# A change to a kernel

A Trainium2 kernel in raw Bass. Each change is traced through the code before it is run; then its result is given, and at the end why.

## The inputs

From the reference program:

~~~python
kernel_name = 'mk_gps_d1_gnn_r32_7ec29e'
~~~

The reference program's inputs, by name, type and shape:

~~~text
x: float32 [3125, 256]
src: int32 [50000]
dst: int32 [50000]
L0_gnn_W_self: float32 [256, 256]
L0_gnn_W_neigh: float32 [256, 256]
L0_mix_kln_weight: float32 [8, 1, 32]
L0_mix_kln_bias: float32 [8, 1, 32]
L0_mix_vln_weight: float32 [8, 1, 32]
L0_mix_vln_bias: float32 [8, 1, 32]
L0_ffn_gate_w: float32 [256, 16]
L0_ffn_gate_b: float32 [16]
L0_ffn_w1: float32 [16, 256, 512]
L0_ffn_w2: float32 [16, 256, 512]
L0_ffn_w3: float32 [16, 512, 256]
~~~

## The kernel

This version passes the check below. Parts that the changes do not touch are left out, as marked.

~~~python
from contextlib import ExitStack
import concourse.bass as bass
from concourse import mybir
F32 = mybir.dt.float32
F16 = mybir.dt.float16
I32 = mybir.dt.int32
U32 = mybir.dt.uint32
ALU = mybir.AluOpType
ACT = mybir.ActivationFunctionType
AX = mybir.AxisListType.X
ds = bass.ds
P = 128
# ... lines 13 to 16 left out
WSCALE = 32.0
def build(nc, x, src, dst, w_self, w_neigh, kln_w, kln_b, vln_w, vln_b,
          gate_w, gate_b, w1, w2, w3, out):
    N, D = x.shape
    TP = 125
    NT = N // TP
    BT = 5
    NB = NT // BT
# ... lines 25 to 30 stand in the diff
    HK = HID // P
    MAXT = 64
    RING = 4
    WPIECE = KC * HID
    WROW = 6 * WPIECE
    assert NT * TP == N and NG * GC * TP == NEDGE and (2 * N + NE * (P - 1)) // P <= MAXT
    hs_dram = nc.dram_tensor("h_sparse_pairs", (N, 2 * D), F16, kind="Internal").ap()
    y_dram = nc.dram_tensor("y_pairs", (N, 2 * D), F16, kind="Internal").ap()
    w_dram = nc.dram_tensor("expert_weight_pairs", (NE, P, WROW), F16, kind="Internal").ap()
    o_dram = nc.dram_tensor("expert_rows", (2 * N + MAXT * P, D), F32, kind="Internal").ap()
    with ExitStack() as ctx:
        def sb(name, shape, dt):
            return ctx.enter_context(nc.sbuf_tensor(name, shape, dt))
        def sem(name):
            return ctx.enter_context(nc.semaphore(name))
        x_sb = sb("x_sb", [TP, NT, D], F32)
        XN, ACC = NT * D, NT * (D + 1)
        arena = sb("arena", [P, XN + ACC], F32)
        xn = arena[0:TP, 0:XN].rearrange("p (t d) -> p t d", t=NT)
        acc = arena[0:TP, XN:XN + ACC].rearrange("p (t d) -> p t d", t=NT)
        wring = arena[:, 0:RING * WROW // 2].bitcast(F16)
        obuf = arena[0:TP, 0:2 * BT * 2 * D].rearrange("p (b t d) -> p b t d", b=2, t=BT)
        wn = sb("wn", [P, KC, D], F32)
        wmix = sb("wmix", [P, KC, D], F32)
        gw = sb("gw", [P, KC, NE], F32)
        ident = sb("ident", [P, P], F32)
        ident16 = sb("ident16", [P, P], F16)
        earlier = sb("earlier", [P, P], F32)
        earlier16 = sb("earlier16", [P, P], F16)
        ones = sb("ones", [P, P], F32)
        ones16 = sb("ones16", [P, P], F16)
        zeros = sb("zeros", [1, 512], F32)
        headmask = sb("headmask", [P, P], F32)
        iota = sb("iota", [TP, N], F32)
        thr = sb("thr", [P, NT - 1], F32)
        iota_tok = sb("iota_tok", [TP, NT, 2], F32)
        iota_slot = sb("iota_slot", [P, MAXT], F32)
        upto = sb("upto", [TP, NE, NE], F32)
        rows = sb("rows", [1, 2 * D + NE], F32)
# ... lines 70 to 87 stand in the diff
        mv = sb("mv", [TP, BT, 2], F32)
        ve = sb("ve", [TP, BT], F32)
        sd = sb("sd", [TP, BT], F32)
        rc = sb("rc", [TP, BT], F32)
        max8 = sb("max8", [TP, BT, 8], F32)
        zc = sb("zc", [TP, NH, HC], F32)
        sq = sb("sq", [TP, NH, HC], F32)
        z = sb("z", [TP, KC, P + 1], F32)
        hm = sb("hm", [TP, NH], F32)
        hv = sb("hv", [TP, NH], F32)
        hsd = sb("hsd", [TP, NH], F32)
        hr = sb("hr", [TP, NH], F32)
        kv1 = sb("kv1", [P, P], F32)
        kv2 = sb("kv2", [P, P], F32)
        xst = sb("xst", [TP, D], F32)
# ... lines 103 to 108 stand in the diff
        pick = sb("pick", [TP, NT, 2], F32)
        gap = sb("gap", [TP, NT], F32)
        wk = sb("wk", [TP, NT, 2], F32)
        ohe = sb("ohe", [TP, 2, NT, NE], F32)
        mask16 = sb("mask16", [TP, NT, NE], F16)
# ... lines 114 to 118 left out
        ends = sb("ends", [TP, NE], F32)
        starts = sb("starts", [TP, NE], F32)
        slot = sb("slot", [TP, NT, 2], F32)
        slot_i = sb("slot_i", [TP, NT, 2], I32)
# ... lines 123 to 131 stand in the diff
        tok = sb("tok", [P, MAXT], F32)
        tok_i = sb("tok_i", [P, MAXT], I32)
        tok_s = sb("tok_s", [P, MAXT], I32)
        wslot = sb("wslot", [P, MAXT], F32)
        eot = sb("eot", [1, MAXT], F32)
        ecmp = sb("ecmp", [1, MAXT, NE - 1], F32)
        tab_e = sb("tab_e", [1, MAXT], I32)
        tab_r = sb("tab_r", [1, MAXT], I32)
        tab_end = sb("tab_end", [1, NE + 2], I32)
        now_tok = sb("now_tok", [P, 2], I32)
        now_dst = sb("now_dst", [P, 2], I32)
        xg = sb("xg", [P, 2, 2 * D], F16)
        xT = sb("xT", [P, 2, 2 * KC, P], F16)
        act1 = wl[:, :].rearrange("p (b h) -> p b h", b=2)
        hid = wp[:, :, :].rearrange("p a n -> p (a n)").bitcast(F32).rearrange("p (b h) -> p b h", b=2)
        hT = sb("hT", [P, 2, 2, HID], F16)
        orow = sb("orow", [P, 2, D], F32)
        bank = [ctx.enter_context(nc.psum_tensor(f"bank{i}", [P, 512], F32)) for i in range(8)]
# ... lines 150 to 156 stand in the diff
        ps_pos = bank[4][0:TP, 0:NT * NE].rearrange("p (t e) -> p t e", t=NT)
        ps_cnt = bank[5][0:TP, 0:NE]
        ps_inv = bank[6][:, 0:2 * MAXT].rearrange("p (a s) -> p a s", a=2)
        ps_xT = [bank[0], bank[1]]
        ps_1 = [bank[2], bank[3]]
        ps_2 = [bank[4], bank[5]]
        ps_o = [bank[6], bank[7]]
# ... lines 164 to 170 left out
        s_cnt = sem("s_cnt")
# ... lines 172 to 183 left out
        s_mm = sem("s_mm")
        s_h = sem("s_h")
        s_sparse = sem("s_sparse")
        s_hi = sem("s_hi")
# ... lines 188 to 198 stand in the diff
        s_hsd = sem("s_hsd")
        s_z = sem("s_z")
        s_gram = sem("s_gram")
        s_kv = sem("s_kv")
        s_xst = sem("s_xst")
        s_xsTp = sem("s_xsTp")
# ... lines 205 to 214 stand in the diff
        s_y = sem("s_y")
        s_T2 = sem("s_T2")
        s_T2c = sem("s_T2c")
        s_lg = sem("s_lg")
# ... lines 219 to 249 left out
        def rows_of(dram, i):
            return dram.rearrange("(b t p) d -> b p t d", t=BT, p=TP)[i]
        def rows_dyn(dram, i):
            return dram.rearrange("(b t p) d -> p b t d", t=BT, p=TP)[:, ds(i, 1), :, :].rearrange(
# ... lines 254 to 266 stand in the diff
            sp.dma_start(e_i[:, 0, :], src.rearrange("(g e) -> g e", g=NG)).then_inc(s_edges, 16)
            sp.dma_start(e_i[:, 1, :], dst.rearrange("(g e) -> g e", g=NG)).then_inc(s_edges, 16)
            for i in range(1, NB):
                sp.wait_ge(s_x, 16 * i)
                sp.dma_start(x_sb[:, BT * i:BT * (i + 1), :], rows_of(x, i)).then_inc(s_x, 16)
            sp.dma_start(wmix[:, :, :], w_self.rearrange("(c p) n -> p c n", p=P)).then_inc(s_small, 16)
# ... lines 273 to 276 left out
            with nc.allow_non_contiguous_dma("512 channel weights"):
                for a, v in enumerate((kln_w, kln_b)):
                    sp.dma_start(kcol[:, a, :], v.rearrange("(c h) a d -> (h a d) c", c=KC)).then_inc(s_small, 16)
# ... lines 280 to 302 stand in the diff
                sp.dma_start(wring[:, e * WROW:(e + 1) * WROW], w_dram[e]).then_inc(s_we, 16)
                sp.wait_ge(s_we, 16 * (e + 1))
            sp.wait_ge(s_etab, 1)
            with nc.sync.Fori(RING, NE) as e:
                done = sp.value_load(tab_end[0:1, ds(e - RING, 1)], min_val=1, max_val=MAXT)
                sp.wait_ge(s_C, done)
                sp.nop(nofuse=True)
                sp.dma_start(wring[:, ds((e % RING) * WROW, WROW)],
                             w_dram[ds(e, 1), :, :].rearrange("a p n -> (a p) n")).then_inc(s_we, 16)
                sp.wait_ge(s_we, 16 * e + 16)
                sp.nop(nofuse=True)
            last_pair = sp.value_load(tab_end[0:1, NE:NE + 1], min_val=NE // 2 - 1, max_val=MAXT // 2 - 1)
# ... lines 315 to 318 left out
            for i in range(NB):
# ... lines 320 to 323 left out
        def _(pool):
            pool.sem_inc(s_lo5, 1)
            pool.sem_inc(s_lo2, 1)
# ... lines 327 to 347 left out
            g.affine_select(out=upto[:, :, :], in_=ones[0:TP, 0:1].unsqueeze(2).to_broadcast([TP, NE, NE]),
# ... lines 349 to 351 left out
            g.affine_select(out=headmask[:, :].rearrange("p (h d) -> p h d", d=HC),
                            in_=headmask[:, :].rearrange("p (h d) -> p h d", d=HC),
                            compare_op=ALU.is_ge, fill=0.0, base=HC - 1, pattern=[[HC, P // HC], [0, HC]],
# ... lines 355 to 357 left out
            def keep_xn(i):
                pool.wait_ge(s_y5, BT * i + BT)
                g.tensor_copy(xn[:, ds(BT * i, BT), :], y5[:, :, :]).then_inc(s_y5copied, 1)
            def low_halves(i, full, ready, signal):
                pool.wait_ge(ready, i + 1)
                g.tensor_tensor(pair5[:, :, 0:D], full[:, :, :], pair5[:, :, D:2 * D], ALU.subtract).then_inc(signal, 1)
            keep_xn(0)
            with g.Fori(0, NB - 1) as i:
                keep_xn(i + 1)
                low_halves(i, hsp5, s_hi, s_lo5)
# ... lines 368 to 375 stand in the diff
                                             bass.IndirectOffsetOnAxis(now_src[:, k:k + 1], 0)).then_inc(s_msg[k], 16)
            with g.Fori(0, NB) as i:
                low_halves(i, y5, s_hi2, s_lo2)
            wide = [TP, 2 * BT, MAXT]
            with g.Fori(0, NB) as i:
                pool.wait_ge(s_ohhi, i + 1)
                g.tensor_tensor(oh_val[:, :, 1, :], oh_hi[:, :, :],
                                wk[:, ds(BT * i, BT), :].rearrange("p t k -> p (t k)").unsqueeze(2).to_broadcast(wide),
                                ALU.mult).then_inc(s_ohw, 1)
            pool.wait_ge(s_etab, 1)
            pool.wait_ge(s_pairs2, 16 * (NB + 1))
# ... lines 387 to 407 left out
        def _(act):
            a = nc.scalar
            act.sem_inc(s_o, 2)
            def roots(i, ready, signal):
                act.wait_ge(ready, i + 1)
                a.activation(sd[:, :], ve[:, :], ACT.Sqrt).then_inc(signal, 1)
            def copy_T(i, k, ready, signal):
                act.wait_ge(ready, BT * i + k + 1)
                a.copy(yT[:, k, :, :], ps_T[k % 2]).then_inc(signal, 1)
            def high_halves(i, full, ready, stored, signal):
                act.wait_ge(ready, i + 1)
                act.wait_ge(stored, 16 * i + 16)
                a.copy(pair5[:, :, D:2 * D], full[:, :, :]).then_inc(signal, 1)
            def copy_h(i, k):
                act.wait_ge(s_mm, BT * i + k + 1)
                a.copy(acc[:, ds(BT * i + k, 1), 0:D].rearrange("p a d -> p (a d)"),
                       ps_h[k % 2][0:TP, 0:D]).then_inc(s_h, 1)
# ... lines 425 to 432 left out
            with a.Fori(0, NB - 1) as i:
                block_1(i + 1)
                high_halves(i, hsp5, s_sparse, s_pairs, s_hi)
            high_halves(NB - 1, hsp5, s_sparse, s_pairs, s_hi)
            for m, t in enumerate((srcT, dstT)):
                for k in range(GC):
                    act.wait_ge(s_eT, GC * (m + 1))
                    a.copy(t[:, :, k], ps_edge[0:TP, 128 * k:128 * k + NG] if m == 0 else
                           bank[3][0:TP, 128 * k:128 * k + NG]).then_inc(s_eTc, 1)
            act.wait_ge(s_eTc, 2 * GC)
            act.wait_ge(s_tabp, 1)
            a.copy(tab[0:1, 0:228], bank[2][0:1, 0:228]).then_inc(s_tab, 1)
            act.wait_ge(s_rowp, 2)
# ... lines 446 to 476 stand in the diff
                    copy_T(i, k, s_T2, s_T2c)
                act.wait_ge(s_pairs2, 16 * i + 16)
                a.copy(pair5[:, :, D:2 * D], y5[:, :, :]).then_inc(s_hi2, 1)
            act.wait_ge(s_gap, NB)
            a.activation(wk[:, :, 1], gap[:, :], ACT.Exp).then_inc(s_exp, 1)
            def index_in(r, b):
                a.copy(now_tok[:, b:b + 1], tok_s[:, ds(2 * r + b, 1)]).then_inc(s_now, 1)
            def silu(r, b):
                j = 2 * r + b
                act.wait_ge(s_h1, j + 1)
                a.activation(act1[:, b, :], ps_1[b][:, :], ACT.Silu, scale=1.0 / WSCALE).then_inc(s_silu, 1)
            def hid_high(r, b):
                act.wait_ge(s_hid, 2 * r + b + 1)
                a.copy(hT[:, b, 0, :], hid[:, b, :]).then_inc(s_hhi, 1)
            def rows_out(r, b, first=False):
                j = 2 * r + b
                if not first:
                    act.wait_ge(s_sc[b], 16 * r)
                a.copy(now_dst[:, b:b + 1], tok_i[:, ds(j, 1)])
                act.wait_ge(s_C, j + 1)
                a.activation(orow[:, b, :], ps_o[b][:, 0:D], ACT.Copy, scale=wslot[:, ds(j, 1)])
# ... lines 498 to 524 left out
            act.wait_ge(s_out, 16 * NB)
        @block.vector
        def _(dve):
            v = nc.vector
            def normalise(i, signal_var, wait_sd, signal_y):
# ... lines 530 to 536 left out
                v.tensor_scalar(ve[:, :], mv[:, :, 1], LN_EPS, None, ALU.add).then_inc(signal_var, 1)
# ... lines 538 to 543 left out
                for k in range(BT):
                    v.tensor_scalar(y5[:, k, :], x_sb[:, ds(BT * i + k, 1), :].rearrange("p a d -> p (a d)"),
                                    mv[:, k, 0:1], rc[:, k:k + 1], ALU.subtract, ALU.mult).then_inc(signal_y, 1)
# ... lines 547 to 553 left out
            def sparse(i):
# ... lines 555 to 558 left out
                for _ in range(TOPK // 8):
                    for k in range(BT):
                        v.max(max8[:, k, :], rep5[:, k, :])
                    dve.drain()
                    for k in range(BT):
                        v.match_replace(rep5[:, k, :], max8[:, k, :], rep5[:, k, :], TAKEN)
                    dve.drain()
                dve.wait_ge(s_lo5, i + 1)
                v.scalar_tensor_tensor(hsp5[:, :, :], rep5[:, :, :], TAKEN, acc[:, ds(BT * i, BT), 0:D],
                                       ALU.is_equal, ALU.mult).then_inc(s_sparse, 1)
# ... lines 569 to 571 left out
            v.tensor_copy(ident16[:, :], ident[:, :])
            v.tensor_copy(ones16[:, :], ones[:, :])
            v.tensor_copy(earlier16[:, :], earlier[:, :]).then_inc(s_consts2, 1)
            dve.wait_ge(s_ef, 1)
            v.tensor_reduce(lohi[:, 0:1], e_f[:, 1, :], AX, ALU.min)
            v.tensor_reduce(lohi[:, 1:2], e_f[:, 1, :], AX, ALU.max)
            dve.drain()
            for a_ in range(2):
                v.tensor_scalar(cmp[:, :], thr[0:NG, :], float(TP), lohi[:, a_:a_ + 1], ALU.mult, ALU.is_le)
# ... lines 581 to 589 stand in the diff
                dve.wait_ge(s_y5copied, i + 1)
                normalise(i + 1, s_var, s_sd, s_y5)
                sparse(i)
# ... lines 593 to 616 stand in the diff
                dve.drain()
                v.tensor_tensor(zc[:, :, :], heads, hm[:, :].unsqueeze(2).to_broadcast([TP, NH, HC]),
                                ALU.subtract).then_inc(s_zc, 1)
            def spread(t):
                dve.wait_ge(s_sq, t + 1)
                v.tensor_reduce(hv[:, :], sq[:, :, :], AX, ALU.add)
                dve.drain()
                v.tensor_scalar(hv[:, :], hv[:, :], 1.0 / (HC - 1), 1e-30, ALU.mult, ALU.max).then_inc(s_hv, 1)
            def scale(t):
                dve.wait_ge(s_hsd, t + 1)
                root_step(hv, hsd, hr)
                v.tensor_scalar(hsd[:, :], hr[:, :], 0.5, MIX_EPS, ALU.mult, ALU.add)
                dve.drain()
                v.reciprocal(hr[:, :], hsd[:, :])
                dve.drain()
                dve.wait_ge(s_gram, t + 1)
                v.tensor_tensor(z[:, :, 0:P].rearrange("p c (h d) -> p c h d", d=HC),
                                zc[:, :, :].rearrange("p (c h) d -> p c h d", c=KC),
                                hr[:, :].rearrange("p (c h) -> p c h", c=KC).unsqueeze(3).to_broadcast(
                                    [TP, KC, NH // KC, HC]), ALU.mult).then_inc(s_z, 1)
            def finish_kv():
                dve.wait_ge(s_gram, NT + 1)
                dve.wait_ge(s_small, 7 * 16)
                dve.wait_ge(s_row, 2)
                for c in range(KC):
                    vw = rowsb[:, c * P:(c + 1) * P]
                    vb = rowsb[:, D + c * P:D + (c + 1) * P]
                    v.tensor_scalar(kv2[:, :], vb, ps_gram[:, c, P:P + 1], None, ALU.mult)
                    v.tensor_tensor(kv1[:, :], ps_gram[:, c, 0:P], vw, ALU.mult)
                    dve.drain()
                    v.tensor_tensor(kv1[:, :], kv1[:, :], kv2[:, :], ALU.add)
                    dve.drain()
                    v.tensor_scalar(kv1[:, :], kv1[:, :], kcol[:, 0, c:c + 1], None, ALU.mult)
                    v.tensor_tensor(kv2[:, :], ps_srow[:, c, :], vw, ALU.mult)
                    dve.drain()
                    v.scalar_tensor_tensor(kv2[:, :], vb, float(N), kv2[:, :], ALU.mult, ALU.add)
                    dve.drain()
                    v.scalar_tensor_tensor(kv1[:, :], kv2[:, :], kcol[:, 1, c:c + 1], kv1[:, :], ALU.mult, ALU.add)
                    dve.drain()
                    v.tensor_tensor(kv1[:, :], kv1[:, :], headmask[:, :], ALU.mult)
                    dve.drain()
                    v.scalar_tensor_tensor(kv1[:, :], kv1[:, :], 1.0 / N, ident[:, :], ALU.mult, ALU.add)
                    dve.drain()
# ... lines 660 to 694 stand in the diff
            v.reciprocal(gap[:, :], rdeg[:, :])
            dve.drain()
            v.tensor_copy(rdeg[:, :], gap[:, :])
            dve.drain()
            dve.wait_ge(s_y5copied, NB)
            with v.Fori(0, NB) as i:
                for k in range(BT):
                    row = x_sb[:, ds(BT * i + k, 1), :].rearrange("p a d -> p (a d)")
                    v.scalar_tensor_tensor(row, acc[:, ds(BT * i + k, 1), 0:D].rearrange("p a d -> p (a d)"),
                                           rdeg[:, ds(BT * i + k, 1)], row, ALU.mult, ALU.add)
# ... lines 705 to 707 left out
                for k in range(BT):
                    dve.wait_ge(s_lg, BT * i + k + 1)
                    v.tensor_tensor(lg5[:, k, :], ps_h[k % 2][0:TP, 0:NE], rowsb[0:TP, 2 * D:], ALU.add).then_inc(s_lgc, 1)
# ... lines 711 to 725 left out
            v.tensor_tensor(mask16[:, :, :], ohe[:, 0, :, :], ohe[:, 1, :, :], ALU.add).then_inc(s_mask, 1)
# ... lines 727 to 766 left out
            with v.Fori(0, NB) as i:
# ... lines 768 to 770 left out
                v.tensor_tensor(oh_hi[:, :, :], iota[:, 0:MAXT].unsqueeze(1).to_broadcast([TP, 2 * BT, MAXT]),
                                spread_out(slot_hi).to_broadcast([TP, 2 * BT, MAXT]), ALU.is_equal).then_inc(s_ohhi, 1)
# ... lines 773 to 790 left out
            dve.wait_ge(s_invp, NB + 1)
# ... lines 792 to 805 left out
            def rows_T(r, b):
                dve.wait_ge(s_xTp, 2 * r + b + 3)
                v.tensor_copy(xT[:, b, :, :], ps_xT[b][:, 0:2 * P].bitcast(F16).rearrange(
                    "p (a m) -> p a m", a=2 * KC)).then_inc(s_xT, 1)
            def gated(r, b):
# ... lines 811 to 813 left out
                v.scalar_tensor_tensor(hid[:, b, :], ps_2[b][:, :], 1.0 / WSCALE, act1[:, b, :], ALU.mult,
                                       ALU.mult).then_inc(s_hid, 1)
            def hid_low(r, b):
                dve.wait_ge(s_hhi, 2 * r + b + 1)
                v.tensor_tensor(hT[:, b, 1, :], hid[:, b, :], hT[:, b, 0, :], ALU.subtract).then_inc(s_hlo, 1)
# ... lines 819 to 824 left out
            with v.Fori(0, last_pair) as r:
# ... lines 826 to 833 left out
            for i in range(NB):
                dve.wait_ge(s_ol[i % 2], 16 * (i // 2 + 1))
                for k in range(2):
                    last = v.tensor_tensor(x_sb[:, BT * i:BT * (i + 1), :], x_sb[:, BT * i:BT * (i + 1), :],
                                           obuf[:, i % 2, :, k * D:(k + 1) * D], ALU.add)
                    if k == 0:
                        dve.drain()
                last.then_inc(s_fin, 1)
# ... lines 842 to 848 stand in the diff
            def turn(i, k, ready, copied):
                pe.wait_ge(ready, BT * i + k + 1)
                for c in range(KC):
                    mm = t_.transpose(ps_T[k % 2][:, c, :], y5[:, k, c * P:(c + 1) * P], ident[0:TP, 0:TP])
                return mm
            def tile_product(i, k, w, width, copied):
                pe.wait_ge(copied, BT * i + k + 1)
                for c in range(KC):
                    mm = t_.matmul(ps_h[k % 2][0:TP, 0:width], yT[:, k, c, :], w[:, c, :],
                                   start=(c == 0), stop=(c == KC - 1))
                return mm
# ... lines 860 to 871 left out
            with t_.Fori(1, NB) as i:
# ... lines 873 to 876 left out
            for m in range(2):
                for k in range(GC):
                    t_.transpose((ps_edge if m == 0 else bank[3])[0:TP, 128 * k:128 * k + NG],
                                 e_f[:, m, k * TP:(k + 1) * TP], ident[0:NG, 0:NG]).then_inc(s_eT, 1)
            pe.wait_ge(s_cnt, 1)
            t_.matmul(bank[2][0:1, 0:128], lohi[:, 3:4], earlier[0:NG, :], start=True, stop=True)
            t_.matmul(bank[2][0:1, 128:228], lohi[:, 2:3], ident[0:NG, 0:NG], start=True, stop=True).then_inc(s_tabp, 1)
            pe.wait_ge(s_small, 7 * 16)
            t_.matmul(bank[0][:, :], ones[0:1, :], rows[:, 0:512], start=True, stop=True).then_inc(s_rowp, 1)
            t_.matmul(bank[1][:, 0:2 * D + NE - 512], ones[0:1, :], rows[:, 512:], start=True, stop=True).then_inc(s_rowp, 1)
            t_.matmul(ps_gram.rearrange("p c m -> p (c m)"), ones[0:1, :], zeros[:, 0:KC * (P + 1)], start=True,
# ... lines 888 to 939 stand in the diff
                block_products(i, s_y, s_T2, s_T2c, gw, NE, s_lg, s_lgc)
            pe.wait_ge(s_mask, 1)
            flat = ps_pos.rearrange("p t e -> p (t e)")
            t_.matmul(flat, earlier16[0:TP, 0:TP], mask16[:, :, :].rearrange("p t e -> p (t e)"), start=True,
                      stop=False, skip_group_check=True)
            for t in range(NT - 1):
                t_.matmul(ps_pos[:, t + 1:NT, :], ones16[0:TP, 0:TP],
                          mask16[:, t:t + 1, :].to_broadcast([TP, NT - 1 - t, NE]), start=False, stop=(t == NT - 2),
                          skip_group_check=True)
            for t in range(NT):
                mm = t_.matmul(ps_cnt, ones16[0:TP, 0:TP], mask16[:, t, :], start=(t == 0), stop=(t == NT - 1))
            mm.then_inc(s_pos, 1)
            t_.matmul(bank[6][:, 0:2 * MAXT], ones[0:1, :], zeros[:, 0:2 * MAXT], start=True, stop=True,
                      skip_group_check=True)
            with t_.Fori(0, NB) as i:
                pe.wait_ge(s_ohv, i + 1)
                pe.wait_ge(s_ohw, i + 1)
                for n in range(2 * BT):
                    mm = t_.matmul(bank[6][:, 0:2 * MAXT], oh_lo[:, n, :],
                                   oh_val[:, n, :, :].rearrange("p a s -> p (a s)"), start=False, stop=True,
                                   skip_group_check=True)
                mm.then_inc(s_invp, 1)
            pe.wait_ge(s_etab, 1)
            def turn_rows(r, b):
                pe.wait_ge(s_xg[b], 16 * r + 16)
                view = ps_xT[b][:, 0:2 * P].bitcast(F16).rearrange("p (a m) -> p a m", a=2 * KC)
                for n in range(2 * KC):
                    mm = t_.transpose(view[:, n, :], xg[:, b, n * P:(n + 1) * P], ident16[:, :])
                mm.then_inc(s_xTp, 1)
            def ring_of(j):
                return pe.value_load(tab_r[0:1, ds(j, 1)], min_val=0, max_val=RING - 1)
            def up(r, b):
# ... lines 972 to 976 left out
                for n, (ps, done) in enumerate(((ps_1[b], s_h1), (ps_2[b], s_h2))):
                    for h in range(HK):
                        first = True
                        for c in range(KC):
                            for wpart, xpart in ((0, 1), (0, 0), (1, 1)):
                                at = (2 * n + wpart) * WPIECE + c * HID + h * P
                                mm = t_.matmul(ps[:, h * P:(h + 1) * P], wring[:, ds(off + at, P)],
                                               xT[:, b, KC * xpart + c, :], start=first,
                                               stop=(c == KC - 1 and wpart == 1))
                                first = False
                    mm.then_inc(done, 1)
            def down(r, b):
# ... lines 989 to 992 left out
                first = True
                for h in range(HK):
                    for hpart, wpart in ((0, 0), (0, 1), (1, 0)):
                        at = (4 + wpart) * WPIECE + h * D
                        mm = t_.matmul(ps_o[b][:, 0:D], hT[:, b, hpart, h * P:(h + 1) * P], wring[:, ds(off + at, D)],
                                       start=first, stop=(h == HK - 1 and hpart == 1))
                        first = False
                mm.then_inc(s_C, 1)
# ... lines 1001 to 1029 left out
    for i, (shape, dtype) in enumerate(_OUTS):
# ... lines 1031 to 1036 left out
~~~

## The check

Each version is built for the chip and then run in the instruction-level simulator with its race detector on. The run must end, and the outputs must be finite and agree with the reference within bounds. A version can fail by a data race, a semaphore race, a deadlock, NaN or inf, wrong values, a read of memory that it has not written, or a refusal by the build. The simulator fills memory that was never written with NaN and refuses most reads of bytes that still belong to an earlier tile.

## Change 1, to the kernel above

~~~diff
--- before.py
+++ after.py
@@ -25,6 +25,7 @@
     KC = D // P
     NEDGE = src.shape[0]
     GC = 4
+    GR = 4
     NG = NEDGE // (GC * TP)
     NH, _, HC = kln_w.shape
     NE, _, HID = w1.shape
@@ -70,18 +71,20 @@
         rowsb = sb("rowsb", [P, 2 * D + NE], F32)
         kcol = sb("kcol", [P, 2, KC], F32)
         e_i = sb("e_i", [NG, 2, GC * TP], I32)
-        rep5 = sb("rep5", [TP, BT, D], F32)
+        rep5_all = sb("rep5", [P, BT * D], F32)
+        rep5 = rep5_all[0:TP, :].rearrange("p (t d) -> p t d", t=BT)
         e_f = sb("e_f", [NG, 2, GC * TP], F32)
         srcT = sb("srcT", [TP, NG, GC], F32)
         dstT = sb("dstT", [TP, NG, GC], F32)
         lohi = sb("lohi", [NG, 4], F32)
         cmp = sb("cmp", [NG, NT - 1], F32)
         tab = sb("tab", [1, 256], I32)
-        now_src = sb("now_src", [TP, 2 * GC], I32)
-        msg = sb("msg", [TP, 2 * GC, 2 * D + 2], F16)
-        oh_dst = sb("oh_dst", [TP, GC, TP], F16)
+        now_src = sb("now_src", [TP, GR * GC], I32)
+        msg = sb("msg", [TP, GR * GC, 2 * D + 2], F16)
+        oh_dst = sb("oh_dst", [TP, 3, GC, TP], F16)
         y5 = sb("y5", [TP, BT, D], F32)
-        hsp5 = sb("hsp5", [TP, BT, D], F32)
+        hsp5_all = sb("hsp5", [P, BT * D], F32)
+        hsp5 = hsp5_all[0:TP, :].rearrange("p (t d) -> p t d", t=BT)
         pair5 = sb("pair5", [TP, BT, 2 * D], F16)
         yT = sb("yT", [P, BT, KC, TP], F32)
         stats = sb("stats", [TP, BT, 6], F32)
@@ -103,6 +106,8 @@
         xsT = sb("xsT", [P, KC, TP], F32)
         wl = sb("wl", [P, WPIECE], F32)
         wp = sb("wp", [P, 2, WPIECE], F16)
+        wl_ring = [wl[:, :], rep5_all[:, 0:WPIECE]]
+        wp_ring = [wp[:, :, :], hsp5_all[:, 0:WPIECE].bitcast(F16).rearrange("p (a n) -> p a n", a=2)]
         rdeg = sb("rdeg", [TP, NT], F32)
         lg5 = sb("lg5", [TP, BT, NE], F32)
         mi5 = sb("mi5", [TP, BT, 8], U32)
@@ -123,9 +128,11 @@
         sl_i = sb("sl_i", [TP, 2, NT, 2], I32)
         slot_hi = sb("slot_hi", [TP, NT, 2], F32)
         slot_lo = sb("slot_lo", [TP, NT, 2], F32)
-        oh_lo = sb("oh_lo", [TP, 2 * BT, P], F32)
-        oh_hi = sb("oh_hi", [TP, 2 * BT, MAXT], F32)
-        oh_val = sb("oh_val", [TP, 2 * BT, 2, MAXT], F32)
+        onehots = msg[:, :, :].rearrange("p k d -> p (k d)").bitcast(F32)
+        oh_lo = onehots[:, 0:2 * BT * P].rearrange("p (n s) -> p n s", n=2 * BT)
+        oh_hi = onehots[:, 2 * BT * P:2 * BT * (P + MAXT)].rearrange("p (n s) -> p n s", n=2 * BT)
+        oh_val = onehots[:, 2 * BT * (P + MAXT):2 * BT * (P + 3 * MAXT)].rearrange(
+            "p (n a s) -> p n a s", n=2 * BT, a=2)
         inv = sb("inv", [P, 2, MAXT], F32)
         free = sb("free", [P, MAXT], F32)
         dest = sb("dest", [P, MAXT], F32)
@@ -150,7 +157,8 @@
         ps_T = [bank[0][:, 0:KC * TP].rearrange("p (c t) -> p c t", c=KC),
                 bank[1][:, 0:KC * TP].rearrange("p (c t) -> p c t", c=KC)]
         ps_h = [bank[2], bank[3]]
-        ps_item = bank[4]
+        ps_first = [bank[1], bank[4]]
+        ps_more = bank[7]
         ps_gram = bank[5][:, 0:KC * (P + 1)].rearrange("p (c m) -> p c m", c=KC)
         ps_srow = bank[6][:, 0:D].rearrange("p (c m) -> p c m", c=KC)
         ps_edge = bank[7]
@@ -188,11 +196,12 @@
         s_lo5 = sem("s_lo5")
         s_pairs = sem("s_pairs")
         s_idx = sem("s_idx")
-        s_msg = [sem(f"s_msg{k}") for k in range(2 * GC)]
+        s_msg = [sem(f"s_msg{k}") for k in range(GR * GC)]
         s_grp = sem("s_grp")
         s_oh = sem("s_oh")
-        s_item = sem("s_item")
-        s_added = sem("s_added")
+        s_first = sem("s_first")
+        s_ohm = sem("s_ohm")
+        s_more = sem("s_more")
         s_zc = sem("s_zc")
         s_sq = sem("s_sq")
         s_hv = sem("s_hv")
@@ -205,10 +214,10 @@
         s_xsT = sem("s_xsT")
         s_mixp = sem("s_mixp")
         s_u = sem("s_u")
-        s_wl = sem("s_wl")
+        s_wl = [sem(f"s_wl{b}") for b in range(2)]
         s_whi = sem("s_whi")
         s_wsplit = sem("s_wsplit")
-        s_wst = sem("s_wst")
+        s_wst = [sem(f"s_wst{b}") for b in range(2)]
         s_x1 = sem("s_x1")
         s_var2 = sem("s_var2")
         s_sd2 = sem("s_sd2")
@@ -254,13 +263,15 @@
                 "p a t d -> p (a t) d")
         def last_user(i, k):
             return BT * i + k - 1 if k >= 2 else (BT * i if k == 0 else BT * i - 1)
-        SEGS = [(0, 16, True, 0), (16, 25, True, 1), (25, 32, False, 1), (32, 48, False, 2), (48, 50, False, None)]
-        NIT = NG // 2
-        assert SEGS[-1][1] == NIT and NIT == 2 * NT
+        SEGS = [(0, 8, True, 0), (8, 12, True, 1), (12, 16, False, 1), (16, 24, False, 2)]
+        NIT = NG // GR
+        PREP = 12
+        assert SEGS[-1][1] == NIT - 1 and 2 * PREP + 1 == NT and NE * 3 == 2 * (NIT - 1)
         @block.sync
         def _(sp):
             sp.sem_inc(s_pairs, 16)
-            sp.sem_inc(s_wst, 16)
+            for b in range(2):
+                sp.sem_inc(s_wst[b], 16)
             sp.sem_inc(s_pairs2, 16)
             sp.dma_start(x_sb[:, 0:BT, :], rows_of(x, 0)).then_inc(s_x, 16)
             sp.dma_start(wn[:, :, :], w_neigh.rearrange("(c p) n -> p c n", p=P)).then_inc(s_w, 16)
@@ -280,23 +291,27 @@
             with nc.sync.Fori(0, NB) as i:
                 sp.wait_ge(s_lo5, i + 2)
                 sp.dma_start(rows_dyn(hs_dram, i), pair5[:, :, :]).then_inc(s_pairs, 16)
+            sp.wait_ge(s_lo5, NB + 1)
+            sp.wait_ge(s_pairs, 16 * (NB + 1))
             for lo, hi, _, m in SEGS:
-                if m is None:
-                    continue
                 w = (w1, w2, w3)[m]
                 with nc.sync.Fori(lo, hi) as it:
-                    e = nc.s_assert_within(it - 16 * m, 0, NE - 1)
-                    sp.wait_ge(s_wsplit, it + 1)
-                    sp.dma_start(wl[:, :].rearrange("p (c n) -> p c n", c=w.shape[1] // P),
-                                 w.rearrange("e (c p) n -> p e c n", p=P)[:, ds(e, 1), :, :].rearrange(
-                                     "p a c n -> p (a c) n")).then_inc(s_wl, 16)
-                    sp.wait_ge(s_wsplit, it + 2)
-                    sp.dma_start(w_dram[ds(e, 1), :, 2 * m * WPIECE:2 * (m + 1) * WPIECE].rearrange("a p n -> (a p) n"),
-                                 wp[:, :, :].rearrange("p a n -> p (a n)")).then_inc(s_wst, 16)
+                    for b in range(2):
+                        e = nc.s_assert_within(2 * it + b - NE * m, 0, NE - 1)
+                        sp.wait_ge(s_wsplit, 2 * it + b + 1)
+                        sp.dma_start(wl_ring[b].rearrange("p (c n) -> p c n", c=w.shape[1] // P),
+                                     w.rearrange("e (c p) n -> p e c n", p=P)[:, ds(e, 1), :, :].rearrange(
+                                         "p a c n -> p (a c) n")).then_inc(s_wl[b], 16)
+                    for b in range(2):
+                        e = nc.s_assert_within(2 * it + b - NE * m, 0, NE - 1)
+                        sp.wait_ge(s_wsplit, 2 * it + b + 3)
+                        sp.dma_start(w_dram[ds(e, 1), :, 2 * m * WPIECE:2 * (m + 1) * WPIECE].rearrange(
+                            "a p n -> (a p) n"), wp_ring[b].rearrange("p a n -> p (a n)")).then_inc(s_wst[b], 16)
             with nc.sync.Fori(0, NB) as i:
                 sp.wait_ge(s_lo2, i + 2)
                 sp.dma_start(rows_dyn(y_dram, i), pair5[:, :, :]).then_inc(s_pairs2, 16)
-            sp.wait_ge(s_wst, 16 * (3 * NE + 1))
+            for b in range(2):
+                sp.wait_ge(s_wst[b], 16 * (3 * NE // 2 + 1))
             sp.wait_ge(s_x1, NB)
             sp.wait_ge(s_u, NT)
             for e in range(RING):
@@ -368,8 +383,8 @@
             low_halves(NB - 1, hsp5, s_hi, s_lo5)
             pool.wait_ge(s_pairs, 16 * (NB + 1))
             with g.Fori(0, NIT) as it:
-                for q in range(2):
-                    pool.wait_ge(s_idx, 2 * it + q + 1)
+                for q in range(GR):
+                    pool.wait_ge(s_idx, GR * it + q + 1)
                     pool.nop(nofuse=True)
                     for k in range(GC * q, GC * (q + 1)):
                         g.indirect_dma_start(msg[:, k, 0:2 * D], None, hs_dram,
@@ -446,31 +461,46 @@
             a.copy(rowsb[:, 0:512], bank[0][:, :]).then_inc(s_row, 1)
             a.copy(rowsb[:, 512:], bank[1][:, 0:2 * D + NE - 512]).then_inc(s_row, 1)
             def sources(it, q):
-                act.wait_ge(s_grp, 2 * it + q + 1)
+                act.wait_ge(s_grp, GR * it + q + 1)
                 a.copy(now_src[:, GC * q:GC * (q + 1)],
-                       srcT[:, ds(2 * it + q, 1), :].rearrange("p a k -> p (a k)")).then_inc(s_idx, 1)
+                       srcT[:, ds(GR * it + q, 1), :].rearrange("p a k -> p (a k)")).then_inc(s_idx, 1)
+            def squares(t):
+                act.wait_ge(s_zc, t + 1)
+                a.activation(sq[:, :, :], zc[:, :, :], ACT.Square).then_inc(s_sq, 1)
+            def head_roots(t):
+                act.wait_ge(s_hv, t + 1)
+                a.activation(hsd[:, :], hv[:, :], ACT.Sqrt).then_inc(s_hsd, 1)
+            def take_xn(t):
+                act.wait_ge(s_xsTp, t + 1)
+                a.copy(xst[:, :], xn[:, ds(t, 1), :].rearrange("p a d -> p (a d)")).then_inc(s_xst, 1)
+            def take_xsT(t):
+                act.wait_ge(s_xsTp, t + 2)
+                a.copy(xsT[:, :, :], ps_T[0]).then_inc(s_xsT, 1)
+            def high_weights(it, b):
+                act.wait_ge(s_wl[b], 16 * it + 16)
+                act.wait_ge(s_wst[b], 16 * it + 16)
+                a.mul(wp_ring[b][:, 0, :], wl_ring[b], WSCALE).then_inc(s_whi, 1)
+            for q in range(GR):
+                sources(0, q)
+            squares(0)
+            head_roots(0)
             for lo, hi, prepare, m in SEGS:
-                t0 = 0 if prepare else NT
-                with a.Fori(lo - t0, hi - t0) as t:
-                    it = t + t0
-                    sources(it, 0)
-                    if prepare:
-                        act.wait_ge(s_zc, t + 1)
-                        a.activation(sq[:, :, :], zc[:, :, :], ACT.Square).then_inc(s_sq, 1)
-                    else:
-                        act.wait_ge(s_xsTp, t + 1)
-                        a.copy(xst[:, :], xn[:, ds(t, 1), :].rearrange("p a d -> p (a d)")).then_inc(s_xst, 1)
-                    sources(it, 1)
-                    if prepare:
-                        act.wait_ge(s_hv, t + 1)
-                        a.activation(hsd[:, :], hv[:, :], ACT.Sqrt).then_inc(s_hsd, 1)
-                    else:
-                        act.wait_ge(s_xsTp, t + 2)
-                        a.copy(xsT[:, :, :], ps_T[0]).then_inc(s_xsT, 1)
-                    if m is not None:
-                        act.wait_ge(s_wl, 16 * it + 16)
-                        act.wait_ge(s_wst, 16 * it + 16)
-                        a.mul(wp[:, 0, :], wl[:, :], WSCALE).then_inc(s_whi, 1)
+                with a.Fori(lo, hi) as it:
+                    for h in range(2):
+                        t = 2 * it + h + 1 if prepare else 2 * (it - PREP) + h
+                        if prepare:
+                            squares(t)
+                        else:
+                            take_xn(t)
+                        sources(it + 1, 2 * h)
+                        if prepare:
+                            head_roots(t)
+                        else:
+                            take_xsT(t)
+                        high_weights(it, h)
+                        sources(it + 1, 2 * h + 1)
+            take_xn(NT - 1)
+            take_xsT(NT - 1)
             with a.Fori(0, NB) as i:
                 roots(i, s_var2, s_sd2)
                 for k in range(BT):
@@ -581,9 +611,7 @@
                 dve.drain()
                 v.tensor_reduce(lohi[:, 2 + a_:3 + a_], cmp[:, :], AX, ALU.add)
                 dve.drain()
-            v.tensor_tensor(lohi[:, 3:4], lohi[:, 3:4], lohi[:, 2:3], ALU.subtract)
-            dve.drain()
-            v.tensor_scalar(lohi[:, 3:4], lohi[:, 3:4], 1.0, None, ALU.add).then_inc(s_cnt, 1)
+            v.tensor_tensor(lohi[:, 3:4], lohi[:, 3:4], lohi[:, 2:3], ALU.subtract).then_inc(s_cnt, 1)
             with v.Fori(0, NB - 1) as i:
                 dve.wait_ge(s_x, 16 * i + 32)
                 dve.wait_ge(s_T, BT * i + BT)
@@ -593,24 +621,34 @@
             sparse(NB - 1)
             dve.drain()
             v.memset(acc[:, :, :], 0.0)
-            def group(it, q):
-                gi = 2 * it + q
-                first = dve.value_load(tab[0:1, ds(gi, 1)], min_val=0, max_val=NG * NT)
-                end = dve.value_load(tab[0:1, ds(gi + 1, 1)], min_val=1, max_val=NG * NT)
-                tile0 = dve.value_load(tab[0:1, ds(gi + 128, 1)], min_val=0, max_val=NT - 1)
-                with v.Fori(first, end) as item:
-                    tile = nc.s_assert_within(item - first + tile0, 0, NT - 1)
-                    dve.drain()
-                    v.tensor_tensor(
-                        oh_dst[:, :, :],
-                        iota[:, ds(tile * TP, TP)].unsqueeze(1).to_broadcast([TP, GC, TP]),
-                        dstT[:, ds(gi, 1), :].rearrange("p a k -> p (a k)").unsqueeze(2).to_broadcast([TP, GC, TP]),
-                        ALU.is_equal).then_inc(s_oh, 1)
-                    dve.wait_ge(s_item, item + 1)
-                    v.tensor_tensor(acc[:, ds(tile, 1), :].rearrange("p a d -> p (a d)"), ps_item[0:TP, 0:D + 1],
-                                    acc[:, ds(tile, 1), :].rearrange("p a d -> p (a d)"), ALU.add)
-            def centre(t):
-                heads = xn[:, ds(t, 1), :].rearrange("p a (h c) -> p (a h) c", c=HC)
+            def ids(gi):
+                return dstT[:, ds(gi, 1), :].rearrange("p a k -> p (a k)").unsqueeze(2).to_broadcast([TP, GC, TP])
+            def tile_ids(tile):
+                return iota[:, ds(tile * TP, TP)].unsqueeze(1).to_broadcast([TP, GC, TP])
+            def onehots_of(gi, tile0, b):
+                dve.drain()
+                v.tensor_tensor(oh_dst[:, b, :, :], tile_ids(tile0), ids(gi), ALU.is_equal).then_inc(s_oh, 1)
+            def add_to(tile, ps):
+                v.tensor_tensor(acc[:, ds(tile, 1), :].rearrange("p a d -> p (a d)"), ps[0:TP, 0:D + 1],
+                                acc[:, ds(tile, 1), :].rearrange("p a d -> p (a d)"), ALU.add)
+            def sums(gi, b, tile0, first, end):
+                dve.wait_ge(s_first, gi + 1)
+                add_to(tile0, ps_first[b])
+                with v.If(first < end):
+                    with v.Fori(first, end) as item:
+                        tile = nc.s_assert_within(item - first + tile0 + 1, 0, NT - 1)
+                        dve.drain()
+                        v.tensor_tensor(oh_dst[:, 2, :, :], tile_ids(tile), ids(gi), ALU.is_equal).then_inc(s_ohm, 1)
+                        dve.wait_ge(s_more, item + 1)
+                        add_to(tile, ps_more)
+            def load_table(it, n):
+                more = [dve.value_load(tab[0:1, ds(GR * it + q, 1)], min_val=0, max_val=NG * NT)
+                        for q in range(GR + 1)]
+                tile0 = [dve.value_load(tab[0:1, ds(GR * it + q + 128, 1)], min_val=0, max_val=NT - 1)
+                         for q in range(n)]
+                return more, tile0
+            def centre(n, tile):
+                heads = xn[:, ds(tile, 1), :].rearrange("p a (h c) -> p (a h) c", c=HC)
                 v.tensor_reduce(hm[:, :], heads, AX, ALU.add)
                 dve.drain()
                 v.tensor_scalar(hm[:, :], hm[:, :], 1.0 / HC, None, ALU.mult)
@@ -660,35 +698,50 @@
                     v.tensor_tensor(wmix[:, c, c * P:(c + 1) * P], wmix[:, c, c * P:(c + 1) * P], kv1[:, :], ALU.add)
                     dve.drain()
                 v.tensor_copy(kv2[:, 0:1], kv1[:, 0:1]).then_inc(s_kv, 1)
-            def low_weights(it):
-                dve.wait_ge(s_whi, it + 1)
-                v.scalar_tensor_tensor(wp[:, 1, :], wl[:, :], WSCALE, wp[:, 0, :], ALU.mult,
+            def low_weights(it, b):
+                dve.wait_ge(s_whi, 2 * it + b + 1)
+                v.scalar_tensor_tensor(wp_ring[b][:, 1, :], wl_ring[b], WSCALE, wp_ring[b][:, 0, :], ALU.mult,
                                        ALU.subtract).then_inc(s_wsplit, 1)
             def mixed(t):
                 dve.wait_ge(s_mixp, t + 1)
                 v.tensor_tensor(x_sb[:, ds(t, 1), :].rearrange("p a d -> p (a d)"), ps_h[0][0:TP, 0:D],
                                 x_sb[:, ds(t, 1), :].rearrange("p a d -> p (a d)"), ALU.add).then_inc(s_u, 1)
-            dve.sem_inc(s_wsplit, 1)
+            dve.sem_inc(s_wsplit, 2)
             dve.wait_ge(s_tab, 1)
             dve.wait_ge(s_eTc, 2 * GC)
+            tile0 = dve.value_load(tab[0:1, 128:129], min_val=0, max_val=NT - 1)
+            onehots_of(0, tile0, 0)
+            centre(0, NT - 1)
+            spread(0)
+            scale(0)
             for lo, hi, prepare, m in SEGS:
-                t0 = 0 if prepare else NT
-                with v.Fori(lo - t0, hi - t0) as t:
-                    it = t + t0
-                    if prepare:
-                        centre(t)
-                    group(it, 0)
-                    if prepare:
-                        spread(t)
-                    if m is not None:
-                        low_weights(it)
-                    if prepare:
-                        scale(t)
-                    group(it, 1)
-                    if not prepare:
-                        mixed(t)
-                if hi == NT:
+                with v.Fori(lo, hi) as it:
+                    more, tile0 = load_table(it, GR + 1)
+                    for h in range(2):
+                        n = 2 * it + h + 1
+                        if prepare:
+                            centre(n, n - 1)
+                        for q in (2 * h, 2 * h + 1):
+                            gi = GR * it + q
+                            onehots_of(gi + 1, tile0[q + 1], (q + 1) % 2)
+                            sums(gi, q % 2, tile0[q], more[q], more[q + 1])
+                            if q % 2 == 0:
+                                if prepare:
+                                    spread(n)
+                                low_weights(it, h)
+                            elif prepare:
+                                scale(n)
+                            else:
+                                mixed(2 * (it - PREP) + h)
+                if hi == PREP:
                     finish_kv()
+            more, tile0 = load_table(NIT - 1, GR)
+            for q in range(GR):
+                gi = GR * (NIT - 1) + q
+                if q < GR - 1:
+                    onehots_of(gi + 1, tile0[q + 1], (q + 1) % 2)
+                sums(gi, q % 2, tile0[q], more[q], more[q + 1])
+            mixed(NT - 1)
             dve.drain()
             v.tensor_scalar(rdeg[:, :], acc[:, :, D], 1.0, None, ALU.max)
             dve.drain()
@@ -842,7 +895,7 @@
         @block.tensor
         def _(pe):
             t_ = nc.tensor
-            pe.sem_inc(s_grp, 2)
+            pe.sem_inc(s_grp, GR)
             pe.sem_inc(s_invp, 1)
             pe.sem_inc(s_xTp, 2)
             pe.wait_ge(s_consts2, 1)
@@ -888,52 +941,69 @@
                       stop=True, skip_group_check=True)
             t_.matmul(ps_srow.rearrange("p c m -> p (c m)"), ones[0:1, :], zeros[:, 0:D], start=True, stop=True,
                       skip_group_check=True).then_inc(s_gram, 1)
-            def group(it, q):
-                gi = 2 * it + q
-                first = pe.value_load(tab[0:1, ds(gi, 1)], min_val=0, max_val=NG * NT)
-                end = pe.value_load(tab[0:1, ds(gi + 1, 1)], min_val=1, max_val=NG * NT)
+            def product(onehot, ps, q):
+                for k in range(GC):
+                    row = msg[:, GC * q + k, :]
+                    t_.matmul(ps[0:TP, 0:D + 1], oh_dst[:, onehot, k, :], row[:, D:2 * D + 1],
+                              start=(k == 0), stop=False, skip_group_check=True)
+                    mm = t_.matmul(ps[0:TP, 0:D], oh_dst[:, onehot, k, :], row[:, 0:D],
+                                   start=False, stop=(k == GC - 1), skip_group_check=True)
+                return mm
+            def group(it, q, more):
                 for k in range(GC * q, GC * (q + 1)):
                     pe.wait_ge(s_msg[k], 16 * it + 16)
+                pe.wait_ge(s_oh, GR * it + q + 1)
                 pe.nop(nofuse=True)
-                with t_.Fori(first, end) as item:
-                    pe.wait_ge(s_oh, item + 1)
-                    for k in range(GC):
-                        row = msg[:, GC * q + k, :]
-                        t_.matmul(ps_item[0:TP, 0:D + 1], oh_dst[:, k, :], row[:, D:2 * D + 1],
-                                  start=(k == 0), stop=False, skip_group_check=True)
-                        mm = t_.matmul(ps_item[0:TP, 0:D], oh_dst[:, k, :], row[:, 0:D],
-                                       start=False, stop=(k == GC - 1), skip_group_check=True)
-                    mm.then_inc(s_item, 1)
+                product(q % 2, ps_first[q % 2], q).then_inc(s_first, 1)
+                with t_.If(more[q] < more[q + 1]):
+                    with t_.Fori(more[q], more[q + 1]) as item:
+                        pe.wait_ge(s_ohm, item + 1)
+                        product(2, ps_more, q).then_inc(s_more, 1)
                 pe.drain().then_inc(s_grp, 1)
+            def load_table(it):
+                return [pe.value_load(tab[0:1, ds(GR * it + q, 1)], min_val=0, max_val=NG * NT)
+                        for q in range(GR + 1)]
+            def gram(n):
+                pe.wait_ge(s_z, n + 1)
+                for c in range(KC):
+                    t_.matmul(ps_gram[:, c, :], z[:, c, 0:P], z[:, c, :], start=False, stop=True,
+                              skip_group_check=True)
+                t_.matmul(ps_srow, ones[0:TP, :], z[:, :, 0:P], start=False, stop=True,
+                          skip_group_check=True).then_inc(s_gram, 1)
+            def turn_xn(t):
+                pe.wait_ge(s_xst, t + 1)
+                for c in range(KC):
+                    mm = t_.transpose(ps_T[0][:, c, :], xst[:, c * P:(c + 1) * P], ident[0:TP, 0:TP])
+                mm.then_inc(s_xsTp, 1)
+            def mix(t):
+                pe.wait_ge(s_xsT, t + 1)
+                for c in range(KC):
+                    mm = t_.matmul(ps_h[0][0:TP, 0:D], xsT[:, c, :], wmix[:, c, :], start=(c == 0),
+                                   stop=(c == KC - 1))
+                mm.then_inc(s_mixp, 1)
             pe.wait_ge(s_tab, 1)
+            gram(0)
             for lo, hi, prepare, _ in SEGS:
-                if lo == NT:
+                if lo == PREP:
                     pe.wait_ge(s_kv, 1)
                     pe.wait_ge(s_row, 2)
                     pe.sem_inc(s_xsTp, 1)
-                t0 = 0 if prepare else NT
-                with t_.Fori(lo - t0, hi - t0) as t:
-                    it = t + t0
-                    group(it, 0)
-                    if prepare:
-                        pe.wait_ge(s_z, t + 1)
-                        for c in range(KC):
-                            t_.matmul(ps_gram[:, c, :], z[:, c, 0:P], z[:, c, :], start=False, stop=True,
-                                      skip_group_check=True)
-                        t_.matmul(ps_srow, ones[0:TP, :], z[:, :, 0:P], start=False, stop=True,
-                                  skip_group_check=True).then_inc(s_gram, 1)
-                    else:
-                        pe.wait_ge(s_xst, t + 1)
-                        for c in range(KC):
-                            mm = t_.transpose(ps_T[0][:, c, :], xst[:, c * P:(c + 1) * P], ident[0:TP, 0:TP])
-                        mm.then_inc(s_xsTp, 1)
-                    group(it, 1)
-                    if not prepare:
-                        pe.wait_ge(s_xsT, t + 1)
-                        for c in range(KC):
-                            mm = t_.matmul(ps_h[0][0:TP, 0:D], xsT[:, c, :], wmix[:, c, :], start=(c == 0),
-                                           stop=(c == KC - 1))
-                        mm.then_inc(s_mixp, 1)
+                with t_.Fori(lo, hi) as it:
+                    more = load_table(it)
+                    for h in range(2):
+                        group(it, 2 * h, more)
+                        if not prepare:
+                            turn_xn(2 * (it - PREP) + h)
+                        group(it, 2 * h + 1, more)
+                        if prepare:
+                            gram(2 * it + h + 1)
+                        else:
+                            mix(2 * (it - PREP) + h)
+            more = load_table(NIT - 1)
+            for q in range(GR):
+                group(NIT - 1, q, more)
+            turn_xn(NT - 1)
+            mix(NT - 1)
             block_products(0, s_y, s_T2, s_T2c, gw, NE, s_lg, s_lgc)
             with t_.Fori(1, NB) as i:
                 pe.wait_ge(s_lgc, BT * i)
~~~

### Trace

1. The diff, hunk by hunk.
- Constants: `GR = 4` is added.
- SBUF: `rep5` and `hsp5` become views of [P, BT*D] tensors. `now_src` and `msg` grow to 16 entries, and `oh_dst` becomes [TP, 3, GC, TP].
- Weight rings: `wl_ring` and `wp_ring` put their second slot in rep5 and hsp5.
- `oh_lo`, `oh_hi` and `oh_val` become views of `msg`.
- PSUM: `ps_first` is banks 1 and 4, `ps_more` is bank 7.
- Semaphores: 16 `s_msg`, `s_first`, `s_ohm`, `s_more`, and pairs of `s_wl` and `s_wst`.
- SEGS: 24 trips plus one peeled trip, with `PREP = 12`.
- SP: two weight pieces per trip. Pool: four groups per trip.
- ACT: `sources` runs one trip ahead, and the head and x work is restructured.
- DVE: the `+ 1.0` on `lohi` goes; one-hots run one group ahead; extra tiles sit in an `If`; there is a tail after the loops.
- PE: the matching restructure.

2. Sizes. The old assert gives NT = 25, NG = 100, so NIT = 25; NE*3 = 48 gives NE = 16. The bank views fit D = 256, HID = 512, WPIECE = 1024. A slot of 1024 fp32 fits in BT*D = 1280. `msg` is 16*514 fp16 = 4112 fp32, and the one-hots need 10*(128+192) = 3200. SBUF falls: +8224 +2000 +32 -12800 bytes. D+1 = 257 columns fit a bank.

3. Table. `lohi[:, 3]` is now tiles minus one, so `tab[gi]` is the exclusive sum of extra tiles. The highest prefix index is 96+4 = 100. The highest tile0 index in the loop is 92+4+128 = 224, below 228. The empty range is covered by `v.If(first < end)` and its PE twin, which read the same values.

4. Are rep5 and hsp5 free when the first load lands? SP waits `s_lo5` >= NB+1 = 6. That is the initial 1 plus five `low_halves`, the last of which follows `s_hi` and `s_sparse` for block 4. All readers of hsp5 and rep5 in this phase have finished.

5. Weight counts. `s_wsplit` starts at 2. Piece n loads at >= n+1, so piece n-2 is split. It stores at >= n+3, so piece n is split. ACT waits `s_wst[b]` >= 16*it+16; the initial 16 admits it = 0, and it = 1 needs store 0. The last value is 16*25, which SP awaits. Neither `s_wl[b]` nor `s_wst[b]` has two DMAs in flight.

6. Gather slots. `s_grp` starts at 4; `sources(it, q)` waits 4*it+q+1, which group (it-1, q) provides. For (1,0) that is 5, the first PE group. PE had waited for those gathers, so `now_src` and `msg` are both free. ACT's last trip prepares it = 24, which Pool takes in its own last trip and PE in the peeled trip.

7. Bank 1 still holds the row broadcast read by ACT. Can group 0 overwrite it early? PE waits for `s_msg`, whose gather waits for `s_idx`, raised by an ACT copy behind the `rowsb` copies. The Trainium skill (PSUM) makes the ACT queue strict FIFO, and the later copy's completion carries the earlier one. Bank 7 is covered by `s_eTc` through DVE and `s_ohm`.

8. Reuse of `ps_first[b]` and `oh_dst[b]`. Group gi writes after `s_oh` >= gi+1; `onehots_of(gi)` stands after `sums(gi-2)` and drains first, so the old sum was read. DVE overwrites the one-hot after `s_first` of gi-2. The extra slot alternates through `s_ohm` and `s_more`, with a drain per item.

9. Head pipeline. `centre(0, NT-1)` reads xn tile 24, written by `keep_xn(4)`. `sparse(4)` waited `s_lo5` >= 5, raised by `low_halves(3)`, which Pool runs after `keep_xn(4)`. Trips: n = 1 uses tile 0, n = 24 uses tile 23. `scale(1)` needs `s_gram` 2, which `gram(0)` gives before the loop. The final value 26 is NT+1. Waits on ACT, DVE and PE for it = 0 (squares, group 0, spread, root, weights, group 1, scale, gram) form no cycle.

10. Mixing. `turn_xn(t)` follows `take_xn(t)`, which ACT runs after `take_xsT(t-1)`, so bank 0 is read. `mix(t+1)` comes after a group whose one-hot DVE issued behind `mixed(t)`, so bank 2 is read. t runs 0 to 23, then 24 in the tail.

11. Adjacent DVE additions into `acc`. Each `add_to` reads and writes `acc[tile]`. In the loops, the order is `sums(gi-1)`, then `onehots_of(gi+1)`, which begins with `dve.drain()`, then `sums(gi)`. Extra items drain themselves. So every addition into a tile is preceded by a drain there.

12. The tail differs. `if q < GR - 1:` skips `onehots_of` for q = 3. After the last `add_to` of `sums(98, ...)`, DVE reaches `dve.wait_ge(s_first, 100)` and `add_to(tile0[3], ...)` with no drain and no other vector instruction. Does the wait order them? `s_first` = 100 comes from PE group 99, which needs `s_oh` >= 100, raised by `onehots_of(99)` before `sums(98)`. PE can raise it without the addition of group 98 having finished. The `If` branches on registers loaded earlier and waits for nothing on the data path.

13. Do the two touch the same bytes? Group 98 ends at its highest destination tile and group 99 starts at its lowest. The input order is not printed. The first-tile and extra-tile table suits edges ordered by destination; then edges 49000 to 49999 fall near nodes 3062 to 3124, tile 24 in both groups. The second addition then reads `acc[24]` while the first may still be writing. The Trainium skill (VectorE) says program order does not make a same-engine read after write safe. With edges in random order the pair would be tiles 24 and 0, and disjoint.

14. One-hots over `msg`. DVE writes them after `s_first` 100 and the waits on `s_more`, so all gathers and products have finished; Pool's half waits `s_ohhi`. The lines that set column 2*D of `msg` are left out.

15. Weighing: counts, banks and ring reuse hold. The exposed place is the undrained pair of accumulations at groups 98 and 99, met if their boundary tile is the same, which ordered edges make likely. The forecast is a race on `acc`; the remaining doubt is the edge order.

Verdict before the run: it fails with a data race (chance of passing: 36 in 100).

### Result

The version failed with a data race.

~~~text
RaceCondition: Single-core race (core 0)
READ(arena) without proper synchronization with prior op WRITE(arena) which is DVE instruction #939, but this READ is only synchronized with DVE instructions through #938.
Prior Instruction I-3751 : DVE TensorTensor out=[dt.float32@arena_set:R[DVE_tmp_3758][[12825, 125], [1, 257]]] in=[dt.float32@bank1_set:[[512, 125], [1, 257]], dt.float32@arena_set:R[DVE_tmp_3758][[12825, 125], [1, 257]]] op=AluOpType.add 
Current Instruction I-3805 : DVE TensorTensor out=[dt.float32@arena_set:R[DVE_tmp_3812][[12825, 125], [1, 257]]] in=[dt.float32@bank4_set:[[512, 125], [1, 257]], dt.float32@arena_set:R[DVE_tmp_3812][[12825, 125], [1, 257]]] op=AluOpType.add 
~~~

## Trying a fix

Steps 12 and 13 found this fault: prior I-3751 (DVE #939, bank1) is the group 98 addition, current I-3805 (bank4) the group 99 one. Synchronization reaches only #938. The skipped `onehots_of` took its drain along; the q = 3 branch must supply one.

~~~diff
--- before.py
+++ after.py
@@ -741,4 +741,6 @@
                 if q < GR - 1:
                     onehots_of(gi + 1, tile0[q + 1], (q + 1) % 2)
+                else:
+                    dve.drain()
                 sums(gi, q % 2, tile0[q], more[q], more[q + 1])
             mixed(NT - 1)
~~~

The drain stands after the first-tile and any extra-tile addition of group 98 and before `sums(99, ...)`, so `acc` is written before it is read again. It changes no semaphore count, and the PE product of group 99 does not depend on it, so no deadlock follows. Every other pair of additions already has a drain. What remains is a later fault hidden by the stop, such as one in the reused `msg` bytes or left-out lines; passing is likely. Chance of passing: 90 in 100.

The patched version passed the check.

The pass confirms that the missing drain was the fault; the patched version was not run on a chip. The added `dve.drain()` cures it: group 98's addition ends before group 99's reads `acc`. No look-ahead and no other part of the change is given up. A drain at the head of `sums` would serve too, but would repeat the one in `onehots_of` for the other groups. The left-out lines are tested only as part of the whole.

## Why change 1 failed

The deciding rule is the message's, supported by the Trainium skill on VectorE: program order does not make a same-engine read after write safe. Before the change, the `dve.drain()` ahead of every item's one-hot stood between any two additions into `acc`. Chip harm is unclear: the page's measured stale reads are of a scalar operand and a tile's tail, not a whole row read again in step.

The trace in hindsight. The forecast of a data race was right. Step 12 decided it, by finding both the pair without a drain and the reason why the wait on `s_first` does not cover it.

Step 13 rested on a guess about edge order. The result settles the part that mattered, the shared boundary tile, since the two additions touched the same bytes. It also shows bank1, not `ps_more`, as the earlier source, so the prior group's last addition was its first-tile one.

The patched version's pass shows that the ring, bank and count steps hide no further failure under this check. Step 14 leaned on left-out lines for column 2*D of `msg`, and that pass raises no complaint there.

To carry over. When a loop is software-pipelined and its last trip peeled, check whether the look-ahead call skipped there also carried the drain between two accumulations into the same tile; a wait on the producing matmul does not replace it where that matmul can finish without the earlier accumulation having finished.
